# Post-norm transformer decoder layer with ternary feed-forward weights

A Trainium2 kernel in raw Bass, and a series of changes to it. Each change is traced through the code, then its result is given.

The kernel runs self-attention, cross-attention and a feed-forward block for eight batches, with a layer norm after each of the three. `order` builds one list of stages, and every engine walks that list and acts on the stages that concern it, so a stage's place in the list fixes its place in each engine's program. Queries and keys are split into three bfloat16 parts, stacked through DRAM into rows 0 to 95 of qs and ks; rows 96 to 127 carry the row maximum and a selector, so that the Ta and Tb matmuls yield scores with the maximum subtracted. GpSimd turns w1 and w2 into the ternary t1 and t2 in sixteen Y pieces, and the feed-forward buffers hh and hl are allocated after the stack holding qs and ks is closed. Semaphore counts, computed from positions in TURNS, RESULTS, SUMS and ENDS, order the engines and the reuse of PSUM banks.

## The inputs

The reference program's inputs, by name, type and shape:

~~~text
x: float32 [8, 112, 256]
ctx_1024: float32 [8, 375, 256]
L0_attn_Wq: float32 [256, 256]
L0_attn_Wk: float32 [256, 256]
L0_attn_Wv: float32 [256, 256]
L0_attn_Wout: float32 [256, 256]
L0_attn_bout: float32 [256]
L0_ffn_W1: float32 [1024, 256]
L0_ffn_b1: float32 [1024]
L0_ffn_W2: float32 [256, 1024]
L0_ffn_b2: float32 [256]
~~~

## The kernel

This version passes the check below.

~~~python
from contextlib import ExitStack
import concourse.bass as bass
from concourse import mybir
F32 = mybir.dt.float32
F32R = mybir.dt.float32r
BF16 = mybir.dt.bfloat16
F16 = mybir.dt.float16
ALU = mybir.AluOpType
ACT = mybir.ActivationFunctionType
AX = mybir.AxisListType
P = 128
EPS = 1e-5
HEADS = 16
BANK = 512
Q_PARTS = (0, 0, 1, 1, 0, 2)
K_PARTS = (0, 1, 0, 1, 2, 0)
GROUPS = len(Q_PARTS)
PIECES = 16
MAX_ROW = 96
def order(batches, chunks):
    lag = [("Sa", 0), ("L1", 3), ("M", 1), ("F", 4), ("V", 2), ("L2", 4), ("Ta", 1), ("W", 2), ("C", 3),
           ("Tb", 1), ("G", 4), ("D", 3), ("A", 2), ("Sb", 0), ("B", 2), ("E", 3)]
    half, last = batches // 2, batches - 1
    steps = []
    y = h = 0
    for i in range(batches + 3):
        for s, l in lag:
            if 0 <= i - l < batches:
                steps.append((s, i - l))
            if i > 3 and (s, l) in (("L2", 4), ("E", 3)):
                steps += [("Y", k) for k in range(y, min(y + 2, PIECES))]
                y = min(y + 2, PIECES)
        if i == 3:
            steps.append(("X", 0))
        if i >= batches:
            steps += [("H", k) for k in range(h, min(h + 3, chunks))]
            h = min(h + 3, chunks)
    steps += [("F", last), ("I", 0), ("L2", last), ("I", 1), ("L3", 0), ("G", last), ("I", 2), ("L3", 1),
              ("I", 3), ("L3", 2)]
    steps += [("H", chunks)] + [("L3", half - 1)] + [("H", n) for n in range(chunks + 1, 2 * chunks)]
    for b in range(half, batches):
        steps.append(("I", b))
        if b > half:
            steps.append(("L3", b - 1))
    steps.append(("L3", last))
    return steps
def decoder_layer(nc, x, xT, ctx, ctxT, WqT, WkT, WvT, WoT, bo, W1T, b1, W2T, b2, out):
    NB, N, C = x.shape
    S = ctx.shape[1]
    FF = W1T.shape[1]
    D = C // HEADS
    CC = C // P
    FC = FF // P
    SP_ = 125
    SC = S // SP_
    HPC = P // D
    HB = NB // 2
    HN = HB * N
    CR = 4
    QUADS = HEADS // 4
    assert CC * P == C and SC * SP_ == S and HN <= BANK and 4 * N <= BANK and GROUPS * D == MAX_ROW
    ORDER = order(NB, FC)
    with ExitStack() as ctx_:
        def sb(name, shape, dt=F32):
            return ctx_.enter_context(nc.sbuf_tensor(name, shape, dt))
        def sem(name):
            return ctx_.enter_context(nc.semaphore(name))
        x_sb = sb("x_sb", [N, NB, C])
        wo = sb("wo", [P, CC, C])
        w1 = sb("w1", [P, CC * FF]); w2 = sb("w2", [P, FC * C])
        t1 = sb("t1", [P, CC, FF], F16)
        t2 = sb("t2", [P, FC, C], F32R)
        wtmp = sb("wtmp", [P, CC * FF])
        wsum = sb("wsum", [P, 2]); thr = sb("thr", [P, 6])
        bo_bc = sb("bo_bc", [N, C]); b2_bc = sb("b2_bc", [N, C])
        b1_sb = sb("b1_sb", [P, FC])
        ctx_sb = sb("ctx_sb", [SP_, SC, CR, C])
        ctxT_sb = sb("ctxT_sb", [P, CC, CR, S])
        ones = sb("ones", [P, P]); identf = sb("identf", [P, P])
        identb = sb("identb", [P, P], BF16)
        half_neg = sb("half_neg", [P, 1])
        v_sb = sb("v_sb", [N, NB, HEADS, 32])
        mx = sb("mx", [N, 2, HEADS]); mcat = sb("mcat", [N, 2, 2 * HEADS], BF16)
        sel = sb("sel", [2 * HEADS, HEADS, N], BF16)
        mT = sb("mT", [2 * HEADS, 2, N], BF16)
        pT = sb("pT", [N, 2, HEADS, N])
        rden = sb("rden", [N, 2, HEADS]); a_sb = sb("a_sb", [N, 2, C])
        aT = sb("aT", [P, 2, CC, N])
        stats = sb("stats", [N, 3, 6]); mv = sb("mv", [N, 3, 2]); rstd = sb("rstd", [N, 3, 2])
        nmax = sb("nmax", [N, 2]); den = sb("den", [N, 2]); rdx = sb("rdx", [N, 2])
        with ExitStack() as early:
            def sbe(name, shape, dt=F32):
                return early.enter_context(nc.sbuf_tensor(name, shape, dt))
            xT_sb = sbe("xT_sb", [P, CC, NB * N])
            wq = sbe("wq", [P, CC, C]); wk = sbe("wk", [P, CC, C]); wv = sbe("wv", [P, CC, C])
            qk = [sbe(f"qk_part{n}", [P, 2, CC, NB * N], BF16) for n in range(3)]
            rest = sbe("rest", [P, 2, HN])
        y = sb("y", [N, 3, C])
        x1 = sb("x1", [N, 3, C]); x1T = sb("x1T", [P, 2, CC, N])
        pv = sb("pv", [P, 2, 4 * N])
        px = sb("px", [N, 2, S]); pxT = sb("pxT", [SP_, 2, SC, N])
        x2 = sb("x2", [N, NB, C])
        x2h = sb("x2h", [P, CC, NB * N], F16); x2l = sb("x2l", [P, CC, NB * N], F16)
        h = sb("h", [P, 2, HN])
        o_sb = sb("o_sb", [N, 2, C])
        early_bytes = 4 * (CC * NB * N + 3 * CC * C + 2 * HN) + 3 * 2 * 2 * CC * NB * N
        late_bytes = 4 * (2 * 4 * N + 3 * C + 3 * C + 2 * CC * N + 2 * S + 2 * SC * N + NB * C + 2 * HN + 2 * C) \
            + 2 * 2 * CC * NB * N
        sb("gap", [P, max(early_bytes - late_bytes, 4) // 4 + 16])
        with ExitStack() as attention:
            qs = attention.enter_context(nc.sbuf_tensor("qs", [P, HEADS, NB * N], BF16))
            ks = attention.enter_context(nc.sbuf_tensor("ks", [P, HEADS, NB * N], BF16))
        hh = sb("hh", [P, FC, HN], F32R); hl = sb("hl", [P, FC, HN], F32R)
        parts = nc.dram_tensor("parts", (2, 2, 3, HEADS * D, HN), BF16, kind="Internal").ap()
        banks = ctx_.enter_context(nc.psum_tensor("banks", [P, 8, BANK], F32))
        bank_s = [0, 1]
        bank_t = [2, 3]
        bank_tp = [4, 5]
        bank_mm = [6, 7]
        in_qk = sem("in_qk"); in_xT = [sem("in_xT0"), sem("in_xT1")]; in_wv = sem("in_wv")
        in_ffn = sem("in_ffn"); in_x = sem("in_x"); in_wo = sem("in_wo")
        in_b1 = sem("in_b1")
        in_ctxT = [sem(f"in_ctxT{b}") for b in range(NB)]; in_ctx = [sem(f"in_ctx{b}") for b in range(NB)]
        const_ready = sem("const_ready"); const_step = sem("const_step")
        proj_done = sem("proj_done"); part1_done = sem("part1_done"); rest_done = sem("rest_done")
        part2_done = sem("part2_done"); part3_done = sem("part3_done")
        parted = [[sem(f"parted{i}{j}") for j in range(2)] for i in range(2)]
        sel_done = sem("sel_done"); sel_placed = sem("sel_placed")
        stacked = [sem("stacked0"), sem("stacked1")]
        v_done = sem("v_done"); v_kept = sem("v_kept")
        wsum_done = sem("wsum_done"); thr_done = sem("thr_done")
        tern_step = sem("tern_step"); tern_done = sem("tern_done")
        xb_done = sem("xb_done")
        s_done = sem("s_done"); max_done = sem("max_done"); mcat_step = sem("mcat_step")
        mcat_done = sem("mcat_done"); m_turned = sem("m_turned"); m_placed = [sem("m_placed0"), sem("m_placed1")]
        t_done = sem("t_done"); exp_done = sem("exp_done"); pv_kept = sem("pv_kept")
        rden_done = sem("rden_done")
        turned = sem("turned")
        tp_free = [sem("tp_free0"), sem("tp_free1")]
        mm_done = sem("mm_done")
        x2h_done = sem("x2h_done")
        y_done = sem("y_done"); bn_done = sem("bn_done"); var_done = sem("var_done")
        eps_done = sem("eps_done"); rstd_done = sem("rstd_done"); ln_done = sem("ln_done")
        nmax_done = sem("nmax_done"); px_done = sem("px_done"); rdx_done = sem("rdx_done")
        x2b_done = sem("x2b_done")
        hid_done = sem("hid_done"); gelu_done = sem("gelu_done"); hh_done = sem("hh_done"); hl_done = sem("hl_done")
        stored = [sem("stored0"), sem("stored1")]
        block = ctx_.enter_context(nc.Block())
        TURNS = [st for st in ORDER if st[0] in "MWXACEG"]
        RESULTS = [st for st in ORDER if st[0] in "VBDFI"]
        SUMS = [st for st in ORDER if st[0] in "BFI"]
        ENDS = [st for st in ORDER if st[0] in ("L1", "L2", "L3")]
        SUM_OF = {"L1": "B", "L2": "F", "L3": "I"}
        END_OF = {s: l for l, s in SUM_OF.items()}
        def count(uses, stage, b):
            return uses.index((stage, b)) + 1
        def tp_of(stage, b):
            return banks[:, bank_tp[(count(TURNS, stage, b) - 1) % 2], :]
        def bank_of(stage, b):
            return (count(RESULTS, stage, b) - 1) % 2
        def piece(n):
            width = 2 * CC * FF // PIECES
            n %= PIECES // 2
            return slice(n * width, (n + 1) * width)
        def tp_read(eng, stage, b):
            use = count(TURNS, stage, b)
            eng.wait_ge(tp_free[(use - 1) % 2], (use + 1) // 2)
        def tp_freed(stage, b):
            return tp_free[(count(TURNS, stage, b) - 1) % 2]
        def quads(stage):
            return range(QUADS // 2) if stage[1] == "a" else range(QUADS // 2, QUADS)
        def cols(b):
            return slice(b * N, (b + 1) * N)
        @block.sync
        def _(sp):
            sp.dma_start(wq[:, :, :], WqT.rearrange("(c p) n -> p c n", p=P)).then_inc(in_qk, 16)
            xv = xT.rearrange("(c p) n -> p c n", p=P)
            sp.dma_start(xT_sb[:, :, 0:HN], xv[:, :, 0:HN]).then_inc(in_xT[0], 16)
            sp.dma_start(wk[:, :, :], WkT.rearrange("(c p) n -> p c n", p=P)).then_inc(in_qk, 16)
            sp.dma_start(xT_sb[:, :, HN:2 * HN], xv[:, :, HN:2 * HN]).then_inc(in_xT[1], 16)
            sp.dma_start(wv[:, :, :], WvT.rearrange("(c p) n -> p c n", p=P)).then_inc(in_wv, 16)
            sp.wait_ge(sel_done, 3)
            for b in range(NB):
                sp.dma_start(ks[MAX_ROW:P, :, cols(b)], sel[:, :, :]).then_inc(sel_placed, 16)
            def stack(half):
                cs = slice(half * HN, (half + 1) * HN)
                for side in range(2):
                    for r, made in enumerate((part1_done, part2_done, part3_done)):
                        sp.wait_ge(made, CC * (2 * half + side + 1))
                        sp.dma_start(parts[half, side, r].rearrange("(c p) n -> p c n", p=P),
                                     qk[r][:, side, :, cs]).then_inc(parted[half][side], 16)
                for side, (dst, rows) in enumerate(((qs, Q_PARTS), (ks, K_PARTS))):
                    sp.wait_ge(parted[half][side], 16 * 3)
                    for g in range(GROUPS):
                        sp.dma_start(dst[g * D:(g + 1) * D, :, cs],
                                     parts[half, side, rows[g]].rearrange("(h d) n -> d h n", d=D)
                                     ).then_inc(stacked[half], 16)
            stack(0)
            stack(1)
            sp.dma_start(x_sb[:, :, :], x.rearrange("b n c -> n b c")).then_inc(in_x, 16)
            sp.dma_start(bo_bc[:, :], bo.partition_broadcast(N)).then_inc(in_x, 16)
            sp.dma_start(b2_bc[:, :], b2.partition_broadcast(N)).then_inc(in_x, 16)
            sp.dma_start(b1_sb[:, :], b1).then_inc(in_b1, 16)
            sp.dma_start(wo[:, :, :], WoT.rearrange("(c p) n -> p c n", p=P)).then_inc(in_wo, 16)
            def load_context(b):
                if b >= CR:
                    sp.wait_ge(mm_done, count(RESULTS, "F", b - CR))
                sp.dma_start(ctxT_sb[:, :, b % CR, :],
                             ctxT[b].rearrange("(c p) s -> p c s", p=P)).then_inc(in_ctxT[b], 16)
                sp.dma_start(ctx_sb[:, :, b % CR, :],
                             ctx[b].rearrange("(c p) n -> p c n", p=SP_)).then_inc(in_ctx[b], 16)
            for stage, b in ORDER:
                if stage == "Sa":
                    load_context(b)
                if stage == "Sa" and b == 1:
                    sp.dma_start(w1[:, :].rearrange("p (c f) -> p c f", c=CC),
                                 W1T.rearrange("(c p) f -> p c f", p=P)).then_inc(in_ffn, 16)
                    sp.dma_start(w2[:, :].rearrange("p (c n) -> p c n", c=FC),
                                 W2T.rearrange("(c p) n -> p c n", p=P)).then_inc(in_ffn, 16)
                if stage == "L3":
                    sp.wait_ge(ln_done, count(ENDS, "L3", b))
                    sp.dma_start(out[b], o_sb[:, b % 2, :]).then_inc(stored[b % 2], 16)
            for k in range(2):
                sp.wait_ge(stored[k], 16 * HB)
        @block.gpsimd
        def _(pool):
            pool.memset(half_neg[:, :], -0.5).then_inc(const_ready, 1)
            pool.memset(ones[:, :], 1.0).then_inc(const_ready, 1)
            pool.memset(identf[:, :], 0.0).then_inc(const_step, 1)
            pool.memset(identb[:, :], 0.0).then_inc(const_step, 1)
            pool.wait_ge(const_step, 2)
            for ident in (identf, identb):
                pool.affine_select(out=ident[:, :], in_=ident[:, :], compare_op=ALU.not_equal, fill=1.0,
                                   base=0, pattern=[[-1, P]], channel_multiplier=1).then_inc(const_ready, 1)
            pool.memset(sel[:, :, :], 0.0).then_inc(sel_done, 1)
            for r in range(2):
                pool.wait_ge(sel_done, r + 1)
                pool.affine_select(out=sel[:, :, :], in_=sel[:, :, :], compare_op=ALU.not_equal, fill=-1.0,
                                   base=-r * HEADS, pattern=[[-1, HEADS], [0, N]],
                                   channel_multiplier=1).then_inc(sel_done, 1)
            pool.wait_ge(sel_done, 3)
            pool.memset(v_sb[:, :, :, D:], 0.0).then_inc(const_step, 1)
            pool.wait_ge(const_step, 3)
            pool.memset(v_sb[:, :, :, D:D + 1], 1.0).then_inc(const_ready, 1)
            pool.wait_ge(in_x, 48)
            pool.tensor_tensor(x_sb[:, :, :], x_sb[:, :, :],
                               bo_bc[:, :].unsqueeze(1).broadcast_to((N, NB, C)), ALU.add).then_inc(xb_done, 1)
            sums = 0
            for stage, b in ORDER:
                if stage in ("B", "F", "I"):
                    k = sums % 3
                    sums += 1
                    pool.wait_ge(var_done, sums)
                    pool.tensor_scalar(rstd[:, k, 0:1], mv[:, k, 1:2], EPS, None, ALU.add).then_inc(eps_done, 1)
                    pool.wait_ge(eps_done, sums)
                    pool.tensor_tensor(rstd[:, k, 1:2], rstd[:, k, 0:1], half_neg[0:N, :],
                                       ALU.pow).then_inc(rstd_done, 1)
                if stage == "Y":
                    if b == 0:
                        pool.wait_ge(thr_done, 2)
                    n, cs = b // (PIECES // 2), piece(b)
                    w, t = (w1, t1) if n == 0 else (w2, t2)
                    if n:
                        pool.wait_ge(tern_done, b - PIECES // 2 + 1)
                    pool.tensor_scalar(wtmp[:, cs], w[:, cs], thr[:, 2 + n:3 + n], None,
                                       ALU.is_lt).then_inc(tern_step, 1)
                    pool.wait_ge(tern_step, 2 * b + 1)
                    pool.tensor_scalar(w[:, cs], w[:, cs], thr[:, n:n + 1], None,
                                       ALU.is_gt).then_inc(tern_step, 1)
                    pool.wait_ge(tern_step, 2 * b + 2)
                    pool.tensor_tensor(t[:, :, :].rearrange("p c n -> p (c n)")[:, cs], w[:, cs],
                                       wtmp[:, cs], ALU.subtract).then_inc(tern_done, 1)
                if stage == "G":
                    pool.wait_ge(turned, count(TURNS, "G", b))
                    pool.tensor_tensor(x2[:, b, :], x2[:, b, :], b2_bc[:, :], ALU.add).then_inc(x2b_done, 1)
        @block.scalar
        def _(act):
            pieces = [(half, side, c) for half in range(2) for side in range(2) for c in range(CC)]
            def part2(n):
                half, side, c = pieces[n]
                act.wait_ge(rest_done, n + 1)
                act.activation(qk[1][:, side, c, half * HN:(half + 1) * HN], rest[:, n % 2, :],
                               ACT.Copy).then_inc(part2_done, 1)
            for n, (half, side, c) in enumerate(pieces):
                act.wait_ge(proj_done, n + 1)
                act.activation(qk[0][:, side, c, half * HN:(half + 1) * HN], banks[:, n % 4, 0:HN],
                               ACT.Copy).then_inc(part1_done, 1)
                if n:
                    part2(n - 1)
            part2(len(pieces) - 1)
            act.wait_ge(const_ready, 5)
            for b in range(NB):
                act.wait_ge(v_done, b + 1)
                act.activation(v_sb[:, b, :, 0:D],
                               banks[0:N, 4 + b % 4, 0:C].rearrange("n (h d) -> n h d", d=D),
                               ACT.Copy).then_inc(v_kept, 1)
            for stage, b in ORDER:
                if stage in ("Sa", "Sb") and b == 2:
                    act.wait_ge(in_ffn, 32)
                    k, w = (0, w1) if stage == "Sa" else (1, w2)
                    if k:
                        act.wait_ge(wsum_done, 1)
                    act.activation(wtmp[:, :], w[:, :], ACT.Abs,
                                   accum_out=wsum[:, k:k + 1]).then_inc(wsum_done, 1)
                if stage == "M":
                    tp_read(act, "M", b)
                    act.dma_start(qs[MAX_ROW:P, :, cols(b)],
                                 mT[:, b % 2, :].unsqueeze(1).broadcast_to((2 * HEADS, HEADS, N))).then_inc(m_placed[b % 2], 16)
                if stage in ("Ta", "Tb"):
                    for q in quads(stage):
                        n = QUADS * b + q
                        act.wait_ge(t_done, n + 1)
                        if b >= 2:
                            act.wait_ge(mm_done, count(RESULTS, "V", b - 2))
                        act.activation(pT[:, b % 2, 4 * q:4 * q + 4, :],
                                       banks[0:N, bank_t[n % 2], 0:4 * N].rearrange("k (h n) -> k h n", n=N),
                                       ACT.Exp, scale=float(D) ** -0.5).then_inc(exp_done, 1)
                if stage == "V":
                    act.wait_ge(mm_done, count(RESULTS, "V", b))
                    if b == 0:
                        act.wait_ge(stacked[1], 16 * GROUPS * 2)
                    if b >= 2:
                        act.wait_ge(turned, count(TURNS, "W", b - 2))
                    act.activation(pv[:, b % 2, :], banks[:, bank_mm[bank_of("V", b)], 0:4 * N], ACT.Copy).then_inc(pv_kept, 1)
                if stage in ("A", "C"):
                    use = count(TURNS, stage, b)
                    act.wait_ge(turned, use)
                    if b >= 2:
                        act.wait_ge(mm_done, count(RESULTS, "B" if stage == "A" else "D", b - 2))
                    act.activation((aT if stage == "A" else x1T)[:, b % 2, :, :],
                                   tp_of(stage, b)[:, 0:CC * N].rearrange("p (c n) -> p c n", n=N),
                                   ACT.Copy).then_inc(tp_freed(stage, b), 1)
                if stage == "D":
                    act.wait_ge(nmax_done, b + 1)
                    if b >= 2:
                        act.wait_ge(turned, count(TURNS, "E", b - 2))
                        act.wait_ge(rdx_done, b - 1)
                    act.activation(px[:, b % 2, :], banks[0:N, bank_mm[bank_of("D", b)], 0:S], ACT.Exp,
                                   bias=nmax[:, b % 2:b % 2 + 1],
                                   accum_out=den[:, b % 2:b % 2 + 1]).then_inc(px_done, 1)
                if stage == "E":
                    act.wait_ge(turned, count(TURNS, "E", b))
                    if b >= 2:
                        act.wait_ge(mm_done, count(RESULTS, "F", b - 2))
                    act.activation(pxT[:, b % 2, :, :],
                                   tp_of(stage, b)[0:SP_, 0:SC * N].rearrange("p (c n) -> p c n", n=N),
                                   ACT.Copy).then_inc(tp_freed(stage, b), 1)
                if stage == "G":
                    act.wait_ge(turned, count(TURNS, "G", b))
                    act.activation(x2h[:, :, cols(b)],
                                   tp_of(stage, b)[:, 0:CC * N].rearrange("p (c n) -> p c n", n=N),
                                   ACT.Copy).then_inc(x2h_done, 1)
                if stage == "H":
                    if b == 0:
                        act.wait_ge(in_b1, 16)
                    act.wait_ge(hid_done, b + 1)
                    if b >= 2:
                        act.wait_ge(hl_done, b - 1)
                    act.activation(h[:, b % 2, :], banks[:, bank_s[b % 2], 0:HN], ACT.Gelu,
                                   bias=b1_sb[:, b % FC:b % FC + 1]).then_inc(gelu_done, 1)
        @block.vector
        def _(dve):
            pieces = [(half, side, c) for half in range(2) for side in range(2) for c in range(CC)]
            def part3(n):
                half, side, c = pieces[n]
                cs = slice(half * HN, (half + 1) * HN)
                dve.wait_ge(part2_done, n + 1)
                dve.tensor_tensor(qk[2][:, side, c, cs], rest[:, n % 2, :], qk[1][:, side, c, cs],
                                  ALU.subtract).then_inc(part3_done, 1)
            for n, (half, side, c) in enumerate(pieces):
                dve.wait_ge(part1_done, n + 1)
                if n >= 2:
                    dve.wait_ge(part3_done, n - 1)
                dve.tensor_tensor(rest[:, n % 2, :], banks[:, n % 4, 0:HN],
                                  qk[0][:, side, c, half * HN:(half + 1) * HN],
                                  ALU.subtract).then_inc(rest_done, 1)
                if n:
                    part3(n - 1)
            part3(len(pieces) - 1)
            sums = 0
            def statistics(k):
                dve.wait_ge(y_done, sums)
                dve.bn_stats(stats[:, k, :], y[:, k, :]).then_inc(bn_done, 1)
                dve.wait_ge(bn_done, sums)
                dve.bn_aggr(mv[:, k, :], stats[:, k, :]).then_inc(var_done, 1)
            for stage, b in ORDER:
                if stage == "X":
                    dve.wait_ge(turned, count(TURNS, "X", 0))
                    dve.tensor_scalar(thr[:, 4:6], tp_of(stage, b)[:, 0:2], 1.0 / (C * FF), 1e-8,
                                      ALU.mult, ALU.max).then_inc(tp_freed(stage, b), 1)
                    tp_read(dve, "X", 0)
                    dve.tensor_scalar(thr[:, 0:2], thr[:, 4:6], 0.5, None, ALU.mult).then_inc(thr_done, 1)
                    dve.tensor_scalar(thr[:, 2:4], thr[:, 4:6], -0.5, None, ALU.mult).then_inc(thr_done, 1)
                if stage in ("Sa", "Sb"):
                    if b >= 2:
                        dve.wait_ge(mcat_done, b - 1)
                    for q in quads(stage):
                        n = QUADS * b + q
                        dve.wait_ge(s_done, n + 1)
                        dve.tensor_reduce(mx[:, b % 2, 4 * q:4 * q + 4],
                                          banks[0:N, bank_s[n % 2], 0:4 * N].rearrange("q (h k) -> q h k", k=N),
                                          AX.X, ALU.max).then_inc(max_done, 1)
                if stage == "Sb":
                    dve.wait_ge(max_done, QUADS * (b + 1))
                    dve.tensor_copy(mcat[:, b % 2, 0:HEADS], mx[:, b % 2, :]).then_inc(mcat_step, 1)
                    dve.wait_ge(mcat_step, b + 1)
                    dve.tensor_tensor(mcat[:, b % 2, HEADS:2 * HEADS], mx[:, b % 2, :],
                                      mcat[:, b % 2, 0:HEADS], ALU.subtract).then_inc(mcat_done, 1)
                if stage == "M":
                    dve.wait_ge(turned, count(TURNS, "M", b))
                    if b >= 2:
                        dve.wait_ge(m_placed[b % 2], 16 * (b // 2))
                    dve.tensor_copy(mT[:, b % 2, :],
                                    tp_of(stage, b)[0:2 * HEADS, 0:N // 2].bitcast(BF16)).then_inc(tp_freed(stage, b), 1)
                if stage == "W":
                    av = tp_of(stage, b)[0:N, :].rearrange("n (h e) -> n h e", e=32)
                    dve.wait_ge(turned, count(TURNS, "W", b))
                    if b >= 2:
                        tp_read(dve, "W", b - 2)
                    dve.reciprocal(rden[:, b % 2, :], av[:, :, D]).then_inc(rden_done, 1)
                    if b >= 2:
                        dve.wait_ge(turned, count(TURNS, "A", b - 2))
                    dve.wait_ge(rden_done, b + 1)
                    dve.tensor_tensor(a_sb[:, b % 2, :].rearrange("n (h d) -> n h d", d=D), av[:, :, 0:D],
                                      rden[:, b % 2, :].unsqueeze(2).broadcast_to((N, HEADS, D)),
                                      ALU.mult).then_inc(tp_freed(stage, b), 1)
                if stage == "D":
                    dve.wait_ge(mm_done, count(RESULTS, "D", b))
                    if b >= 2:
                        dve.wait_ge(px_done, b - 1)
                    dve.tensor_reduce(nmax[:, b % 2:b % 2 + 1], banks[0:N, bank_mm[bank_of("D", b)], 0:S],
                                      AX.X, ALU.max, negate=True).then_inc(nmax_done, 1)
                if stage == "E":
                    dve.wait_ge(px_done, b + 1)
                    dve.reciprocal(rdx[:, b % 2:b % 2 + 1], den[:, b % 2:b % 2 + 1]).then_inc(rdx_done, 1)
                if stage in ("B", "F", "I"):
                    k = sums % 3
                    sums += 1
                    bank = bank_of(stage, b)
                    if sums == 1:
                        dve.wait_ge(stacked[1], 16 * GROUPS * 2)
                    dve.wait_ge(mm_done, count(RESULTS, stage, b))
                    psum = banks[0:N, bank_mm[bank], 0:C]
                    if sums > 3:
                        dve.wait_ge(ln_done, count(ENDS, END_OF[SUMS[sums - 4][0]], SUMS[sums - 4][1]))
                    if stage == "B":
                        if b == 0:
                            dve.wait_ge(xb_done, 1)
                        dve.tensor_tensor(y[:, k, :], psum, x_sb[:, b, :], ALU.add).then_inc(y_done, 1)
                    if stage == "F":
                        dve.wait_ge(rdx_done, b + 1)
                        dve.scalar_tensor_tensor(y[:, k, :], psum, rdx[:, b % 2:b % 2 + 1], x1[:, b % 3, :],
                                                 ALU.mult, ALU.add).then_inc(y_done, 1)
                    if stage == "I":
                        dve.wait_ge(x2b_done, b + 1)
                        dve.tensor_tensor(y[:, k, :], psum, x2[:, b, :], ALU.add).then_inc(y_done, 1)
                    statistics(k)
                if stage in ("L1", "L2", "L3"):
                    use = count(SUMS, SUM_OF[stage], b)
                    k = (use - 1) % 3
                    dve.wait_ge(rstd_done, use)
                    if stage == "L1":
                        if b >= 3:
                            dve.wait_ge(turned, count(TURNS, "C", b - 3))
                        to = x1[:, b % 3, :]
                    if stage == "L2":
                        to = x2[:, b, :]
                    if stage == "L3":
                        if b >= 2:
                            dve.wait_ge(stored[b % 2], 16 * (b // 2))
                        to = o_sb[:, b % 2, :]
                    dve.tensor_scalar(to, y[:, k, :], mv[:, k, 0:1], rstd[:, k, 1:2], ALU.subtract,
                                      ALU.mult).then_inc(ln_done, 1)
                if stage == "G":
                    dve.wait_ge(x2h_done, b + 1)
                    dve.tensor_tensor(x2l[:, :, cols(b)],
                                      tp_of(stage, b)[:, 0:CC * N].rearrange("p (c n) -> p c n", n=N),
                                      x2h[:, :, cols(b)], ALU.subtract).then_inc(tp_freed(stage, b), 1)
                if stage == "H":
                    f = b % FC
                    if b == 0:
                        dve.wait_ge(exp_done, QUADS * NB)
                    if b == FC:
                        dve.wait_ge(mm_done, count(RESULTS, "I", HB - 1))
                    dve.wait_ge(gelu_done, b + 1)
                    dve.tensor_copy(hh[:, f, :], h[:, b % 2, :]).then_inc(hh_done, 1)
                    dve.wait_ge(hh_done, b + 1)
                    dve.tensor_tensor(hl[:, f, :], h[:, b % 2, :], hh[:, f, :].bitcast(F32),
                                      ALU.subtract).then_inc(hl_done, 1)
        @block.tensor
        def _(pe):
            pe.wait_ge(in_qk, 32)
            n = 0
            for half in range(2):
                pe.wait_ge(in_xT[half], 16)
                for w in (wq, wk):
                    for m in range(CC):
                        if n >= 4:
                            pe.wait_ge(rest_done, n - 3)
                        for c in range(CC):
                            mm = pe.matmul(banks[:, n % 4, 0:HN], w[:, c, m * P:(m + 1) * P],
                                           xT_sb[:, c, half * HN:(half + 1) * HN],
                                           start=(c == 0), stop=(c == CC - 1))
                        mm.then_inc(proj_done, 1)
                        n += 1
            pe.wait_ge(in_wv, 16)
            for b in range(NB):
                if b >= 4:
                    pe.wait_ge(v_kept, b - 3)
                for c in range(CC):
                    mm = pe.matmul(banks[0:N, 4 + b % 4, 0:C], xT_sb[:, c, cols(b)], wv[:, c, :],
                                   start=(c == 0), stop=(c == CC - 1))
                mm.then_inc(v_done, 1)
            def bank_tp_ready(stage, b):
                use = count(TURNS, stage, b)
                if use > 2:
                    pe.wait_ge(tp_free[(use - 1) % 2], (use - 1) // 2)
            def bank_mm_ready(stage, b):
                use = count(RESULTS, stage, b)
                if use > 2:
                    last, lb = RESULTS[use - 3]
                    if last == "D":
                        pe.wait_ge(px_done, lb + 1)
                    elif last == "V":
                        pe.wait_ge(pv_kept, lb + 1)
                    else:
                        pe.wait_ge(y_done, count(SUMS, last, lb))
                return banks[0:N, bank_mm[(use - 1) % 2], :]
            def turn(to, src, rows, parts):
                for c in range(parts):
                    w = src.shape[1] // parts
                    mm = pe.transpose(to[0:w, c * rows:(c + 1) * rows],
                                      src[:, c * w:(c + 1) * w], identf[0:rows, 0:rows])
                mm.then_inc(turned, 1)
            pe.wait_ge(v_kept, NB)
            pe.wait_ge(rest_done, 8)
            pe.wait_ge(const_ready, 5)
            for stage, b in ORDER:
                if stage == "X":
                    pe.wait_ge(wsum_done, 2)
                    bank_tp_ready("X", 0)
                    pe.matmul(tp_of(stage, b)[:, 0:2], ones[:, :], wsum[:, 0:2],
                              start=True, stop=True).then_inc(turned, 1)
                if stage in ("Sa", "Sb"):
                    if stage == "Sa" and b % HB == 0:
                        pe.wait_ge(stacked[b // HB], 16 * GROUPS * 2)
                    for q in quads(stage):
                        n = QUADS * b + q
                        if n >= 2:
                            pe.wait_ge(max_done, n - 1)
                        for j in range(4):
                            mm = pe.matmul(banks[0:N, bank_s[n % 2], j * N:(j + 1) * N],
                                           qs[0:MAX_ROW, 4 * q + j, cols(b)], ks[0:MAX_ROW, 4 * q + j, cols(b)],
                                           start=True, stop=True)
                        mm.then_inc(s_done, 1)
                if stage == "M":
                    pe.wait_ge(mcat_done, b + 1)
                    bank_tp_ready("M", b)
                    pe.transpose(tp_of(stage, b)[0:2 * HEADS, 0:N // 2].bitcast(BF16), mcat[:, b % 2, :],
                                 identb[0:N, 0:N]).then_inc(turned, 1)
                if stage in ("Ta", "Tb"):
                    if b == 0:
                        pe.wait_ge(sel_placed, 16 * NB)
                    pe.wait_ge(m_placed[b % 2], 16 * (b // 2 + 1))
                    for q in quads(stage):
                        n = QUADS * b + q
                        if n >= 2:
                            pe.wait_ge(exp_done, n - 1)
                        for j in range(4):
                            mm = pe.matmul(banks[0:N, bank_t[n % 2], j * N:(j + 1) * N],
                                           ks[:, 4 * q + j, cols(b)],
                                           qs[:, 4 * q + j, cols(b)], start=True, stop=True)
                        mm.then_inc(t_done, 1)
                if stage == "V":
                    pe.wait_ge(exp_done, QUADS * (b + 1))
                    bank_mm_ready("V", b)
                    for hd in range(HEADS):
                        r, j = hd // 4, hd % 4
                        mm = pe.matmul(banks[32 * j:32 * j + 32, bank_mm[bank_of("V", b)], r * N:(r + 1) * N],
                                       v_sb[:, b, hd, :], pT[:, b % 2, hd, :], start=True, stop=True)
                    mm.then_inc(mm_done, 1)
                if stage == "W":
                    pe.wait_ge(pv_kept, b + 1)
                    bank_tp_ready("W", b)
                    for r in range(HEADS // 4):
                        mm = pe.transpose(tp_of(stage, b)[0:N, r * P:(r + 1) * P],
                                          pv[:, b % 2, r * N:(r + 1) * N], identf[:, :])
                    mm.then_inc(turned, 1)
                if stage == "A":
                    tp_read(pe, "W", b)
                    bank_tp_ready("A", b)
                    turn(tp_of(stage, b), a_sb[:, b % 2, :], N, CC)
                if stage == "B":
                    tp_read(pe, "A", b)
                    if b == 0:
                        pe.wait_ge(in_wo, 16)
                    to = bank_mm_ready("B", b)
                    for c in range(CC):
                        mm = pe.matmul(to[:, 0:C], aT[:, b % 2, c, :], wo[:, c, :],
                                       start=(c == 0), stop=(c == CC - 1))
                    mm.then_inc(mm_done, 1)
                if stage == "C":
                    pe.wait_ge(ln_done, count(ENDS, "L1", b))
                    bank_tp_ready("C", b)
                    turn(tp_of(stage, b), x1[:, b % 3, :], N, CC)
                if stage == "D":
                    tp_read(pe, "C", b)
                    pe.wait_ge(in_ctxT[b], 16)
                    to = bank_mm_ready("D", b)
                    for c in range(CC):
                        mm = pe.matmul(to[:, 0:S], x1T[:, b % 2, c, :], ctxT_sb[:, c, b % CR, :],
                                       start=(c == 0), stop=(c == CC - 1))
                    mm.then_inc(mm_done, 1)
                if stage == "E":
                    pe.wait_ge(px_done, b + 1)
                    bank_tp_ready("E", b)
                    turn(tp_of(stage, b), px[:, b % 2, :], N, SC)
                if stage == "F":
                    tp_read(pe, "E", b)
                    pe.wait_ge(in_ctx[b], 16)
                    to = bank_mm_ready("F", b)
                    for c in range(SC):
                        mm = pe.matmul(to[:, 0:C], pxT[:, b % 2, c, :], ctx_sb[:, c, b % CR, :],
                                       start=(c == 0), stop=(c == SC - 1))
                    mm.then_inc(mm_done, 1)
                if stage == "G":
                    pe.wait_ge(ln_done, count(ENDS, "L2", b))
                    bank_tp_ready("G", b)
                    turn(tp_of(stage, b), x2[:, b, :], N, CC)
                if stage == "H":
                    half, f = b // FC, b % FC
                    if b == 0:
                        pe.wait_ge(max_done, QUADS * NB)
                        pe.wait_ge(tern_done, PIECES // 2)
                    tp_read(pe, "G", HB * (half + 1) - 1)
                    if b >= 2:
                        pe.wait_ge(gelu_done, b - 1)
                    mms = [(c, part) for c in range(CC) for part in (x2h, x2l)]
                    for i, (c, part) in enumerate(mms):
                        mm = pe.matmul(banks[:, bank_s[b % 2], 0:HN], t1[:, c, f * P:(f + 1) * P],
                                       part[:, c, half * HN:(half + 1) * HN],
                                       start=(i == 0), stop=(i == len(mms) - 1))
                    mm.then_inc(hid_done, 1)
                if stage == "I":
                    to = bank_mm_ready("I", b)
                    if b == 0:
                        pe.wait_ge(tern_done, PIECES)
                    mms = [(f, part) for f in range(FC) for part in (hh, hl)]
                    for i, (f, part) in enumerate(mms):
                        if b % HB == 0:
                            pe.wait_ge(hl_done, FC * (b // HB) + f + 1)
                        mm = pe.matmul(to[:, 0:C], part[:, f, cols(b % HB)], t2[:, f, :],
                                       start=(i == 0), stop=(i == len(mms) - 1))
                    mm.then_inc(mm_done, 1)
    return nc
def kernel(**inputs):
    import numpy as np
    import concourse.bacc as bacc
    from concourse.bass_utils import run_bass_kernel_spmd
    a = {k: np.asarray(v) for k, v in inputs.items()}
    def turned(m):
        return np.ascontiguousarray(np.moveaxis(m, -1, -2))
    x, ctx = a["x"], a["ctx_1024"]
    arrays = {
        "x": x,
        "xT": turned(x.reshape(-1, x.shape[-1])),
        "ctx": ctx,
        "ctxT": turned(ctx),
        "WqT": turned(a["L0_attn_Wq"]), "WkT": turned(a["L0_attn_Wk"]), "WvT": turned(a["L0_attn_Wv"]),
        "WoT": turned(a["L0_attn_Wout"]), "bo": a["L0_attn_bout"],
        "W1T": turned(a["L0_ffn_W1"]), "b1": turned(a["L0_ffn_b1"].reshape(-1, P)),
        "W2T": turned(a["L0_ffn_W2"]), "b2": a["L0_ffn_b2"],
    }
    arrays = {f"in_{k}": np.ascontiguousarray(v) for k, v in arrays.items()}
    nc = bacc.Bacc("TRN2", target_bir_lowering=False, num_devices=1)
    args = [nc.dram_tensor(k, v.shape, mybir.dt.from_np(v.dtype), kind="ExternalInput").ap()
            for k, v in arrays.items()]
    args.append(nc.dram_tensor("out", x.shape, F32, kind="ExternalOutput").ap())
    decoder_layer(nc, *args)
    r = run_bass_kernel_spmd(nc, [arrays], core_ids=[0])
    return r.results[0]["out"]
~~~

## The check

Each version is built for the chip and then run in the instruction-level simulator with its race detector on. The run must end, and the outputs must be finite and agree with the reference within bounds. A version can fail by a data race (a PSUM bank conflict among them), a semaphore race, a deadlock, NaN or inf, wrong values, a read of memory that it has not written, or a refusal by the build. The simulator fills memory that was never written with NaN and refuses most reads of bytes that still belong to an earlier tile.

## Change 1, to the kernel above

~~~diff
--- before.py
+++ after.py
@@ -409,7 +409,7 @@
                 if stage == "M":
                     dve.wait_ge(turned, count(TURNS, "M", b))
                     if b >= 2:
-                        dve.wait_ge(m_placed[b % 2], 16 * (b // 2))
+                        dve.wait_ge(t_done, QUADS * (b - 1))
                     dve.tensor_copy(mT[:, b % 2, :],
                                     tp_of(stage, b)[0:2 * HEADS, 0:N // 2].bitcast(BF16)).then_inc(tp_freed(stage, b), 1)
                 if stage == "W":
@@ -550,7 +550,7 @@
                             pe.wait_ge(max_done, n - 1)
                         for j in range(4):
                             mm = pe.matmul(banks[0:N, bank_s[n % 2], j * N:(j + 1) * N],
-                                           qs[0:MAX_ROW, 4 * q + j, cols(b)], ks[0:MAX_ROW, 4 * q + j, cols(b)],
+                                           qs[:, 4 * q + j, cols(b)], ks[:, 4 * q + j, cols(b)],
                                            start=True, stop=True)
                         mm.then_inc(s_done, 1)
                 if stage == "M":
~~~

The change makes VectorE wait on t_done instead of m_placed before it rewrites mT, and widens the score matmuls in Sa and Sb from rows 0:MAX_ROW to all rows of qs and ks. Two things are to be checked: whether t_done at QUADS * (b - 1) implies that the DMA out of the same mT slot has finished, and whether rows MAX_ROW:P of qs hold written, settled data when those matmuls read them.

Slot `mT[:, b % 2, :]` was last read by ScalarE's DMA of batch b - 2. Ta and Tb of that batch begin with `pe.wait_ge(m_placed[b % 2], 16 * (b // 2 + 1))`, which for b - 2 is 16 * (b // 2), the count VectorE used to wait for. t_done rises once per quad, four per batch, so QUADS * (b - 1) is reached by the last quad of batch b - 2, behind that wait. The slot is free.

Rows 96 to 127 of qs have one writer, the DMA in ScalarE's M branch. For batch 0 it follows VectorE's mT copy, TensorE's M transpose and mcat_done at 1, which needs max_done at 4: all four quads of Sa 0 and Sb 0. In the Sa branch the first matmul of Sa 0 waits only for stacked[0], which fills rows 0 to 95, yet it now reads all 128 rows of qs.

The qs rows are unwritten under every timing, so this matmul breaks on them. On a chip, stale bytes would enter the scores.

Verdict: it reads memory that it has not written, or goes out of bounds.

Result: the version read memory that it had not written, or went out of bounds.

~~~text
RuntimeError: Attempt to read data for sbuf tensor qs (id: 59) accessed memory that's partially uninitialized
~~~

## Change 2, to the kernel above

~~~diff
--- before.py
+++ after.py
@@ -27,10 +27,10 @@
         for s, l in lag:
             if 0 <= i - l < batches:
                 steps.append((s, i - l))
-            if i > 3 and (s, l) in (("L2", 4), ("E", 3)):
-                steps += [("Y", k) for k in range(y, min(y + 2, PIECES))]
-                y = min(y + 2, PIECES)
-        if i == 3:
+            if i > 4 and (s, l) in (("D", 3), ("B", 2)) and y < PIECES:
+                steps.append(("Y", y))
+                y += 1
+        if i == 4:
             steps.append(("X", 0))
         if i >= batches:
             steps += [("H", k) for k in range(h, min(h + 3, chunks))]
@@ -58,7 +58,7 @@
     HN = HB * N
     CR = 4
     QUADS = HEADS // 4
-    assert CC * P == C and SC * SP_ == S and HN <= BANK and 4 * N <= BANK and GROUPS * D == MAX_ROW
+    assert CC * P == C and SC * SP_ == S and HN <= BANK and 4 * N <= BANK and GROUPS * D <= P
     ORDER = order(NB, FC)
     with ExitStack() as ctx_:
         def sb(name, shape, dt=F32):
~~~

The change moves X to i == 4, queues Y steps singly after D and B from i == 5, and loosens the assert on GROUPS * D. Two things are to be checked: whether order emits enough Y steps for tern_done to reach every count that TensorE waits for, and whether X's new place in TURNS keeps each tp_free wait matched to the use of its bank.

The tail of `order` lists I 0 to I 3 and then `range(half, batches)`, so batches is 8 and i ends at 10. The new branch appends one Y at D and one at B for i = 5 to 10: twelve steps, Y 0 to Y 11. Each adds one to tern_done, which ends at 12. H 0 needs 8, supplied by Y 7 in pass i = 8, but I 0 has `pe.wait_ge(tern_done, PIECES)`, which is 16.

X becomes entry 16 of TURNS. It takes the bank of index 1 and waits for tp_free[1] at 7; entries 2, 4 and so on to 14 free that bank seven times. This place holds, and GROUPS * D is still 96.

TensorE therefore stops in I 0. VectorE waits there for mm_done at 33, eight each from V, B, D and F plus I 0's own. GpSimd has no Y left and waits for var_done at 17, which VectorE's I 0 would raise. ScalarE waits for turned at 49, from G 7, queued on TensorE behind I 0. SP waits for ln_done at 17, from L3 0. No engine can move.

Verdict: it deadlocks.

Result: the version deadlocked.

~~~text
DeadlockException: Deadlock detected!
simulate(): machine quiescent with 18 timeline(s) still parked — deadlock:
  core 0 I-1168: parked on SemWait { wait: SyncWait { sync_type: semaphore, id: 160, ant_name: Some("mm_done"), wait_mode: sem_ge_imm, wait_value: Some(33), wait_reg: None }, receive_overhead_ns: 11 }
  core 0 I-146: parked on SemWait { wait: SyncWait { sync_type: semaphore, id: 167, ant_name: Some("ln_done"), wait_mode: sem_ge_imm, wait_value: Some(17), wait_reg: None }, receive_overhead_ns: 0 }
  core 0 I-2192: parked on SemWait { wait: SyncWait { sync_type: semaphore, id: 144, ant_name: Some("tern_done"), wait_mode: sem_ge_imm, wait_value: Some(16), wait_reg: None }, receive_overhead_ns: 12 }
[cut]
~~~

## Change 3, to the kernel above

~~~diff
--- before.py
+++ after.py
@@ -478,8 +478,6 @@
                                       x2h[:, :, cols(b)], ALU.subtract).then_inc(tp_freed(stage, b), 1)
                 if stage == "H":
                     f = b % FC
-                    if b == 0:
-                        dve.wait_ge(exp_done, QUADS * NB)
                     if b == FC:
                         dve.wait_ge(mm_done, count(RESULTS, "I", HB - 1))
                     dve.wait_ge(gelu_done, b + 1)
~~~

The change removes VectorE's wait on exp_done before the first H step writes hh, which is allocated after the attention stack holding qs and ks is closed. Two things are to be checked: whether gelu_done at 1 implies that every Ta and Tb matmul has finished reading qs and ks, and whether every DMA into qs and ks has landed before that first write.

Ta and Tb have lag 1, so Ta 7 and Tb 7 stand in pass i = 8, and `if i >= batches` appends H 0 after that pass's stages. Every Sa, Sb, Ta and Tb matmul thus precedes H 0 in TensorE's program. The page "TensorE: Matmul & The Clock Gate" of the Trainium skill states that matmuls complete in program order, so hid_done at 1 means that all reads of qs and ks have ended. ScalarE's Gelu waits for hid_done at 1, VectorE's copy into hh waits for gelu_done at 1, and the hl write waits for hh_done. The removed exp_done counted ScalarE's reads of PSUM, which hh does not touch.

Twelve transfers fill each half of the stacks; TensorE waits for stacked[0] and stacked[1] at 192 before Sa 0 and Sa 4. It waits for sel_placed at 128 before Ta 0, and for m_placed[0] and m_placed[1] at 64 before Ta 6 and Ta 7. Each figure is the semaphore's full total, so every DMA into qs and ks has landed before H 0, and therefore before hh is written.

Verdict: it passes the check.

Result: the version passed the check.

## Change 4, on top of change 3

~~~diff
--- before.py
+++ after.py
@@ -32,9 +32,9 @@
                 y = min(y + 2, PIECES)
         if i == 3:
             steps.append(("X", 0))
-        if i >= batches:
-            steps += [("H", k) for k in range(h, min(h + 3, chunks))]
-            h = min(h + 3, chunks)
+        if i >= batches - 1:
+            steps += [("H", k) for k in range(h, min(h + 2, chunks))]
+            h = min(h + 2, chunks)
     steps += [("F", last), ("I", 0), ("L2", last), ("I", 1), ("L3", 0), ("G", last), ("I", 2), ("L3", 1),
               ("I", 3), ("L3", 2)]
     steps += [("H", chunks)] + [("L3", half - 1)] + [("H", n) for n in range(chunks + 1, 2 * chunks)]
~~~

The change starts the first-half H steps one iteration earlier, at i >= batches - 1, and queues two per iteration instead of three. Two things are to be checked: whether TensorE's waits at the first H, on max_done, tern_done and the G read, are met by steps queued earlier, and whether the first writes of hh and hl follow the last use of the qs bytes beneath them.

H 0 now stands at the end of pass i = 7. G has lag 4, so G 3, the one that `tp_read(pe, "G", HB * (half + 1) - 1)` names, lies earlier in that pass. Sb 7 lies there too and brings max_done to 32. Four Y steps per pass from i = 4 bring tern_done to 8 in pass 5. The three waits are met.

Ta and Tb have lag 1, so Ta 7 stands in pass 8, behind H 0 and H 1. VectorE's H 0 waits only for gelu_done at 1, then writes hh. One chunk of hh is HN = 4N floats, 16N bytes; one head of qs is 8N bfloat16 values, also 16N bytes, so hh's chunk 0 lies over head 0 of qs for all batches. VectorE reaches M 7 after these writes, and Ta 7 needs the DMA of that mT, so the overwriting comes first under every timing. Ta 7's first matmul then reads head 0 of qs from bytes that hh has taken.

The DMA of M 7 also writes rows 96 to 127 over hh, but I 0 reads hh only later. A chip would compute wrong scores.

Verdict: it reads memory that it has not written, or goes out of bounds.

Result: the version read memory that it had not written, or went out of bounds.

~~~text
RuntimeError: Attempt to read data for sbuf tensor qs (id: 59) accessed memory that's potentially conflicting with
  - hh (line 65, 
~~~
